# A change to a kernel

A Trainium2 kernel in raw Bass. Each change is traced through the code before it is run; then its result is given, and at the end why.

## The inputs

From the reference program:

~~~python
kernel_name = 'mk_adaln_d2_jaxref_r8_d8a1b7'
~~~

The reference program's inputs, by name, type and shape:

~~~text
L0_attn_x: float32 [2, 1024, 128]
L0_attn_Wq: float32 [128, 128]
L0_attn_bq: float32 [128]
L0_attn_Wk: float32 [128, 128]
L0_attn_bk: float32 [128]
L0_attn_Wv: float32 [128, 128]
L0_attn_bv: float32 [128]
L0_attn_Wo: float32 [128, 128]
L0_attn_bo: float32 [128]
L0_attn_alpha: float32 []
L0_ffn_ln1_w: float32 [128]
L0_ffn_ln1_b: float32 [128]
L0_ffn_ln2_w: float32 [128]
L0_ffn_ln2_b: float32 [128]
L0_ffn_smha_sim: float32 [128, 8]
L0_ffn_smha_gates: float32 [8]
L0_ffn_q_proj: float32 [8, 128, 128]
L0_ffn_k_proj: float32 [8, 128, 128]
L0_ffn_v_proj: float32 [8, 128, 128]
L0_ffn_o_proj: float32 [8, 128, 128]
L0_ffn_moe_sim: float32 [128, 8]
L0_ffn_moe_gates: float32 [8]
L0_ffn_w1: float32 [8, 128, 128]
L0_ffn_w2: float32 [8, 128, 128]
L0_c: float32 [2, 128]
L0_wmod: float32 [128, 768]
L1_attn_W_in: float32 [128, 512]
L1_attn_W_conv: float32 [256, 1, 4]
L1_attn_b_conv: float32 [256]
L1_attn_W_x: float32 [256, 33]
L1_attn_W_dt: float32 [1, 256]
L1_attn_b_dt: float32 [256]
L1_attn_W_out: float32 [256, 128]
L1_attn_A_log: float32 [256, 16]
L1_attn_D: float32 [256]
L1_ffn_gate_w: float32 [8, 128]
L1_ffn_gate_bias: float32 [8]
L1_ffn_Wu: float32 [8, 512, 128]
L1_ffn_bu: float32 [8, 512]
L1_ffn_Wd: float32 [8, 128, 512]
L1_ffn_bd: float32 [8, 128]
L1_ffn_sWu: float32 [512, 128]
L1_ffn_sbu: float32 [512]
L1_ffn_sWd: float32 [128, 512]
L1_ffn_sbd: float32 [128]
L1_c: float32 [2, 128]
L1_wmod: float32 [128, 768]
~~~

## The kernel

This version passes the check below. Parts that the changes do not touch are left out, as marked.

~~~python
from collections import namedtuple
from contextlib import ExitStack
import numpy as np
import concourse.bass as bass
from concourse import mybir
F32 = mybir.dt.float32
BF16 = mybir.dt.bfloat16
ALU = mybir.AluOpType
ACT = mybir.ActivationFunctionType
AX = mybir.AxisListType
P = 128
B, T, D = 2, 1024, 128
N = B * T
SUP = 512
NSUP = N // SUP
SUPB = T // SUP
NBLK = N // P
BLKS = SUP // P
NH, HD = 16, 8
HG = 4
NG = NH // HG
QB = T // P
E = 8
DI, DS, KC = 256, 16, 4
# ... lines 25 to 30 left out
NPART = 3
TERMS = NPART * NPART - 1
STACK = TERMS * HD
PRIMED = 1
def columns(parts):
    at, out = 0, {}
# ... lines 37 to 53 left out
def semaphores(sem, prefix, names):
    return namedtuple("Semaphores", names)(*[sem(prefix + name) for name in names])
class Steps:
    def __init__(self, sem):
        self.sem, self.count = sem, 0
    def on(self, engine):
        def step(ins):
            self.count += 1
            ins.then_inc(self.sem, 1)
            engine.wait_ge(self.sem, self.count)
        return step
def apart(engine):
    engine.nop(nofuse=True)
def prime(engine, *sems, count=PRIMED):
    for sem in sems:
        engine.nop(nofuse=True).then_inc(sem, count)
def build(nc, att_in, ffn_in, l1_in, row_in, x_in, out):
    ctx = ExitStack()
    with ctx:
        def sb(name, shape, dt=F32):
            return ctx.enter_context(nc.sbuf_tensor(name, shape, dt))
        def sem(name):
            return ctx.enter_context(nc.semaphore(name))
        m = Shared()
        m.nc, m.sem, m.out = nc, sem, out
        m.xC = sb("xC", [P, N])
# ... lines 80 to 89 left out
        m.sel_e = sb("sel_e", [NPART * E, E, P], BF16)
# ... lines 91 to 96 left out
        m.rwT = sb("rwT", [NPART * E, N], BF16)
        m.sel_n = sb("sel_n", [NPART * 2 * DS, 2 * DS, P], BF16)
        m.arena = sb("arena", [P, 25552])
        m.bank = [ctx.enter_context(nc.psum_tensor(f"bank{i}", [P, 2 * SUP], F32)) for i in range(4)]
        m.qk_parts = nc.dram_tensor("qk_parts", [2, NPART, D, N], BF16).ap()
        m.att_in, m.ffn_in, m.l1_in, m.row_in, m.x_in = att_in, ffn_in, l1_in, row_in, x_in
        m.dve = Steps(sem("dve_step"))
        m.act = Steps(sem("act_step"))
        m.pool = Steps(sem("pool_step"))
        m.att_loaded, m.ffn_loaded, m.l1_loaded = sem("att_loaded"), sem("ffn_loaded"), sem("l1_loaded")
        m.ln = semaphores(sem, "ln_", ("raw_T", "var", "std", "norm", "out_T"))
        m.gt = semaphores(sem, "gate_", ("sq", "simsq", "simstd", "sim", "logits", "saved", "turned", "act_out", "act_in", "split",
                                        "splitT"))
        m.ln_calls = m.gt_calls = 0
        def a(name):
            at, w = ATT_COLS[name]
            return m.att[:, at:at + w]
        def f(name):
            at, w = FFN_COLS[name]
            return m.ffn[:, at:at + w]
        def l(name):
            at, w = L1_COLS[name]
            return m.late[:, at:at + w]
        def r(name):
            at, w = ROW_COLS[name]
            return m.row[:, at:at + w]
        m.a, m.f, m.l, m.r = a, f, l, r
        ar = m.arena
# ... lines 125 to 131 stand in the diff
        feed_forward(m)
        mixer(m)
        experts(m)
# ... lines 135 to 141 stand in the diff
        def _(sp):
            sp.dma_start(m.att[:, :], m.att_in).then_inc(m.att_loaded, 16)
            sp.dma_start(m.row[:, :], m.row_in.partition_broadcast(P)).then_inc(m.att_loaded, 16)
            sp.dma_start(m.xC[:, :], m.x_in).then_inc(m.att_loaded, 16)
            sp.dma_start(m.ffn[:, :], m.ffn_in).then_inc(m.ffn_loaded, 16)
            sp.wait_ge(m.att_loaded, 48)
        @block.gpsimd
        def _(pool):
            step = m.pool.on(pool)
            nc.gpsimd.memset(m.ident[:, :], 0.0)
            nc.gpsimd.memset(m.causal[:, :], 0.0)
            nc.gpsimd.memset(m.sel_e[:, :, :], 0.0)
            nc.gpsimd.memset(m.ones[:, :], 1.0)
            nc.gpsimd.memset(m.eps, EPS)
            nc.gpsimd.memset(vaug[:, :, :, HD:HD + 1], 1.0)
            step(nc.gpsimd.memset(m.small[:, 3:4], 0.0))
            (nc.gpsimd.iota(decay[:, :], pattern=[[1, 2 * T - P]], base=-(T - P), channel_multiplier=-1,
                                allow_small_or_imprecise_dtypes=True)).then_inc(lag_ready, 1)
# ... lines 160 to 163 left out
            for part in range(NPART):
# ... lines 165 to 173 left out
        def _(dve):
            dve.wait_ge(m.att_loaded, 48)
            nc.vector.tensor_scalar(m.small[:, 0:1], m.r("alpha"), -1.0, None, ALU.mult).then_inc(negalpha, 1)
        @block.scalar
        def _(act):
            act.wait_ge(lag_ready, 1)
            step = m.act.on(act)
            step(nc.scalar.activation(decay[:, :], decay[:, :], ACT.Abs))
            act.wait_ge(negalpha, 1)
            nc.scalar.activation(decay[:, :], decay[:, :], ACT.Exp, scale=m.small[:, 0:1])
            nc.scalar.activation(m.rowg[:, 0:2 * E], m.row[:, ROW_COLS["smha_gates"][0]:ROW_COLS["smha_gates"][0] + 2 * E],
                                 ACT.Sigmoid)
def modulation(m):
    nc = m.nc
    silu_ready, mod_summed = m.sem("silu_ready"), m.sem("mod_summed")
# ... lines 189 to 191 left out
    with nc.Block() as block:
        @block.scalar
        def _(act):
            nc.scalar.activation(silu_c, m.a("c"), ACT.Silu).then_inc(silu_ready, 1)
        @block.tensor
        def _(pe):
            pe.wait_ge(silu_ready, 1)
            for layer in range(2):
                w = m.a(f"wmod{layer}")
                for j in range(6):
                    at = (layer * 6 + j) * B
                    mm = nc.tensor.matmul(ps[:, at:at + B], w[:, j * D:(j + 1) * D],
                                          silu_c[:, layer * B:(layer + 1) * B], start=True, stop=True)
            mm.then_inc(mod_summed, 1)
        @block.vector
        def _(dve):
            step = m.dve.on(dve)
            dve.wait_ge(mod_summed, 1)
            step(nc.vector.tensor_copy(m.mod[:, :], ps[:, 0:W]))
            step(nc.vector.tensor_scalar(m.gsign[:, :], m.mod[:, :], 0.0, 2.0, ALU.is_ge, ALU.mult))
            step(nc.vector.scalar_tensor_tensor(out=m.gate[:, :], in0=m.mod[:, :], scalar=-1.0, in1=m.mod[:, :],
                                                op0=ALU.mult, op1=ALU.max))
            step(nc.vector.tensor_scalar(m.gate[:, :], m.gate[:, :], 0.25, None, ALU.max))
            step(nc.vector.scalar_tensor_tensor(out=m.gate[:, :], in0=m.gsign[:, :], scalar=-1.0, in1=m.gate[:, :],
                                                op0=ALU.add, op1=ALU.mult))
            step(nc.vector.tensor_scalar(m.gsign[:, :], m.mod[:, :], 1.0, None, ALU.add))
            step(nc.vector.tensor_scalar(m.small[:, 1:2], m.a("bq"), float(HD) ** -0.5, None, ALU.mult))
    def column(tile, layer, j, b):
        at = (layer * 6 + j) * B + b
        return tile[:, at:at + 1]
# ... lines 222 to 228 stand in the diff
    c4, c1 = call * NSUP, call * NBLK
    t0 = tmp
    xn = m.arena[:, t0:t0 + NSUP * SUP].rearrange("p (s j c) -> p s j c", s=NSUP, j=BLKS)
    t1 = t0 + NSUP * SUP
    stats = m.arena[:, t1:t1 + 96].rearrange("p (k c) -> p k c", c=6)
    mv = m.arena[:, t1 + 96:t1 + 128].rearrange("p (k c) -> p k c", c=2)
    std = m.small[:, 8:8 + NBLK]
    rstd = m.small[:, 24:24 + NBLK]
# ... lines 237 to 242 stand in the diff
                for j in range(BLKS):
                    at = s * SUP + j * P
                    mm = nc.tensor.transpose(raw(s)[:, j * P:(j + 1) * P], src[:, at:at + P], m.ident[:, :])
                mm.then_inc(ln.raw_T, 1)
            for s in range(NSUP):
                pe.wait_ge(ln.norm, c4 + s + 1)
                for j in range(BLKS):
                    mm = nc.tensor.transpose(back(s)[:, j * P:(j + 1) * P], xn[:, s, j, :], m.ident[:, :])
                mm.then_inc(ln.out_T, 1)
        @block.vector
        def _(dve):
            step = m.dve.on(dve)
            def statistics(s):
                dve.wait_ge(ln.raw_T, c4 + s + 1)
                for j in range(BLKS):
                    ins = nc.vector.bn_stats(stats[:, s * BLKS + j, :], raw(s)[:, j * P:(j + 1) * P])
                step(ins)
# ... lines 260 to 277 left out
        def _(act):
            for s in range(NSUP):
                k0 = s * BLKS
                act.wait_ge(ln.var, c4 + s + 1)
                nc.scalar.activation(std[:, k0:k0 + BLKS], mv[:, k0:k0 + BLKS, 1], ACT.Sqrt,
                                     bias=m.eps[:, 0:1]).then_inc(ln.std, 1)
            for s in range(NSUP):
                act.wait_ge(ln.out_T, c4 + s + 1)
                nc.scalar.activation(dst(s), back(s), ACT.Identity, bias=bias(s), scale=scale(s))
def attention_tiles(m):
    ar = m.arena
    t = Shared()
    at = 0
    def take(width):
        nonlocal at
        at += width
        return ar[:, at - width:at]
    t.qpair = take(2 * 2 * T // 2).bitcast(BF16).rearrange("p (u h q) -> p u h q", u=2, h=2)
    t.weighted = take(4 * T).rearrange("p (u k) -> p u k", u=4)
    t.probsT = take(2 * HG * QB * P).rearrange("p (u h k q) -> p u h k q", u=2, h=HG, k=QB)
    t.vstat = take(2 * QB * HG * 32).rearrange("p (u k h c) -> p u k h c", u=2, k=QB, h=HG)
    m.heads_end = at
    t.kpad = take(2 * HG * T // 2).bitcast(BF16).rearrange("p (u h k) -> p u h k", u=2, h=HG)
    t.vaug = take(NBLK * NH * (HD + 1)).rearrange("p (k h c) -> p k h c", k=NBLK, h=NH)
    t.decay = take(2 * T - P)
# ... lines 303 to 308 stand in the diff
    s_first, s_second, s_third = m.sem("part1_ready"), m.sem("part2_ready"), m.sem("part3_ready")
    s_rest, s_qk_free, s_v_free = m.sem("rest_ready"), m.sem("qk_free"), m.sem("v_free")
    parts_stored = m.sem("parts_stored")
    base = N
    full = [m.arena[:, base + i * N:base + (i + 1) * N] for i in range(2)]
    rest = [m.arena[:, base + (2 + i) * N:base + (3 + i) * N] for i in range(2)]
    all_parts = m.arena[:, base + 4 * N:base + 4 * N + 2 * NPART * N // 2].bitcast(BF16).rearrange(
# ... lines 316 to 322 stand in the diff
        @block.tensor
        def _(pe):
            for s in range(NSUP):
                if s >= 2:
                    pe.wait_ge(s_qk_free, 2 * (s - 1))
                    pe.wait_ge(s_v_free, s - 1)
                nc.tensor.matmul(half(m.bank[0], s), m.a("wq"), sup(hC, s), start=True, stop=True).then_inc(s_q, 1)
                nc.tensor.matmul(half(m.bank[1], s), m.a("wk"), sup(hC, s), start=True, stop=True).then_inc(s_k, 1)
                for j in range(BLKS):
                    at = s * SUP + j * P
                    mm = nc.tensor.matmul(half(m.bank[2], s)[:, j * P:(j + 1) * P], hC[:, at:at + P], m.a("wv"),
                                          start=True, stop=True)
                mm.then_inc(s_v, 1)
        @block.scalar
        def _(act):
            for s in range(NSUP):
                act.wait_ge(s_q, s + 1)
                nc.scalar.activation(sup(full[0], s), half(m.bank[0], s), ACT.Identity, bias=m.small[:, 1:2],
                                     scale=float(HD) ** -0.5)
                nc.scalar.activation(sup(parts[0][0], s), half(m.bank[0], s), ACT.Identity, bias=m.small[:, 1:2],
                                     scale=float(HD) ** -0.5).then_inc(s_qk_free, 1)
                act.wait_ge(s_k, s + 1)
                nc.scalar.activation(sup(full[1], s), half(m.bank[1], s), ACT.Identity, bias=m.a("bk"))
                nc.scalar.activation(sup(parts[1][0], s), half(m.bank[1], s), ACT.Identity,
                                     bias=m.a("bk")).then_inc(s_qk_free, 1)
                for i in range(2):
                    act.wait_ge(s_rest, 2 * s + i + 1)
                    nc.scalar.activation(sup(parts[i][1], s), sup(rest[i], s), ACT.Copy).then_inc(s_second, 1)
        @block.vector
        def _(dve):
            for s in range(NSUP):
                for i in range(2):
                    dve.wait_ge(s_qk_free, 2 * s + i + 1)
                    nc.vector.tensor_tensor(sup(rest[i], s), sup(full[i], s), sup(parts[i][0], s),
                                            ALU.subtract).then_inc(s_rest, 1)
                dve.wait_ge(s_v, s + 1)
                nc.vector.tensor_copy(
                    t.vaug[:, s * BLKS:(s + 1) * BLKS, :, 0:HD].rearrange("p k h c -> p (k h) c"),
                    half(m.bank[2], s).rearrange("p (k c) -> p k c", c=HD)).then_inc(s_v_free, 1)
                for i in range(2):
                    dve.wait_ge(s_second, 2 * s + i + 1)
                    nc.vector.tensor_tensor(sup(parts[i][2], s), sup(rest[i], s), sup(parts[i][1], s),
# ... lines 365 to 374 stand in the diff
                step(nc.gpsimd.affine_select(out=m.sel_n[:, :, :], in_=m.sel_n[:, :, :], compare_op=ALU.not_equal, fill=1.0,
                                             base=-part * 2 * DS, pattern=[[-1, 2 * DS], [0, P]], channel_multiplier=1))
        @block.sync
        def _(sp):
            for s in range(NSUP):
                sp.wait_ge(s_third, 2 * (s + 1))
                for i in range(2):
                    sp.dma_start(m.qk_parts[i].rearrange("a d t -> d a t")[:, :, s * SUP:(s + 1) * SUP],
                                 all_parts[:, i, :, s * SUP:(s + 1) * SUP]).then_inc(parts_stored, 16)
            sp.wait_ge(parts_stored, 16 * 2 * NSUP)
# ... lines 385 to 392 stand in the diff
    turnA, turnB = m.bank[2][:, 0:SUP], m.bank[2][:, SUP:2 * SUP]
# ... lines 394 to 400 stand in the diff
            steps(g)
        steps(GROUPS - 1)
# ... lines 403 to 411 stand in the diff
                        for a in range(NPART):
# ... lines 413 to 425 stand in the diff
            pool.wait_ge(z.tiles_zeroed, 1)
            def steps(g):
                vg = t.vaug[:, bass.ds(((g >> 2) & (B - 1)) * QB, QB), bass.ds((g & (NG - 1)) * HG, HG), :]
                for i in range(QB):
                    n = QB * g + i
                    for u in range(HG):
                        k = HG * n + u
                        if i == 0 and u == 2:
                            after(pool, z.pv_done, n - 1)
                            apart(pool)
                            nc.gpsimd.tensor_copy(t.vstat[:, 0, :, :, 0:HD + 1], vg).then_inc(z.v_early, 1)
                        if i == 2 and u == 2:
                            after(pool, z.pv_done, n - 2)
                            apart(pool)
                            nc.gpsimd.tensor_copy(t.vstat[:, 1, :, :, 0:HD + 1], vg).then_inc(z.v_late, 1)
                        slot = k_slot(i, u)
                        after(pool, z.weighted, k + 1)
                        after(pool, z.exped, k - 7)
                        apart(pool)
                        nc.gpsimd.tensor_scalar(negm[:, slot:slot + 1], rowmax[:, slot:slot + 1], -1.0, None,
                                                ALU.mult).then_inc(z.negmax, 1)
            every_group(pool, steps)
        @block.tensor
# ... lines 449 to 456 stand in the diff
                                          t.qpair[:, g & 1, u // 2, i * P:(i + 1) * P],
                                          t.kpad[:, g & 1, u, h * SUP:(h + 1) * SUP], start=True, stop=True)
                mm.then_inc(z.scored, 1)
            def turn(g, i, u):
                k = HG * (QB * g + i) + u
                after(pe, z.exped, k + 1)
                for turned, bank, copied, k0 in ((z.turnedA, turnA, z.copiedA, 0), (z.turnedB, turnB, z.copiedB, KB)):
                    after(pe, copied, k)
                    for j in range(KB):
                        mm = nc.tensor.transpose(bank[:, j * P:(j + 1) * P], t.weighted[:, u, (k0 + j) * P:(k0 + j + 1) * P],
                                                 m.ident[:, :])
                    mm.then_inc(turned, 1)
            def values(g, i, u):
                n, par = QB * g + i, i % 2
                if u == 0:
                    after(pe, z.copiedA, HG * (n + 1))
                    after(pe, z.copiedB, HG * (n + 1))
                    if i == QB - 1:
                        after(pe, z.v_late, g + 1)
                    elif i == 0:
                        after(pe, z.v_early, g + 1)
                    after(pe, z.raw_saved, n - 1)
                for kb in (2 * u, 2 * u + 1):
                    for h in range(HG):
                        mm = nc.tensor.matmul(pv[par][32 * h:32 * (h + 1), :], t.vstat[:, i // (QB - 1), kb, h, :],
                                              t.probsT[:, par, h, kb, :], start=(kb == 0), stop=(kb == QB - 1))
                if u == HG - 1:
                    mm.then_inc(z.pv_done, 1)
            def steps(g):
                first, last = type(g) is int and g == 0, type(g) is int and g == GROUPS - 1
                for i in range(QB):
                    for u in range(HG):
# ... lines 489 to 502 left out
            for u in range(HG):
                values(GROUPS - 1, QB - 1, u)
        @block.vector
        def _(dve):
            def copy_a(g, i, u):
                n, par = QB * g + i, i % 2
                if u == 0:
                    after(dve, z.pv_done, n - 1)
                after(dve, z.turnedA, HG * n + u + 1)
                nc.vector.tensor_copy(t.probsT[:, par, u, 0:KB, :].rearrange("p k q -> p (k q)"), turnA).then_inc(z.copiedA, 1)
            def steps(g):
                for i in range(QB):
                    for u in range(HG):
                        k, slot = HG * (QB * g + i) + u, k_slot(i, u)
                        after(dve, z.turnedB, k - 3)
                        after(dve, z.scored, k + 1)
                        start = (QB - 1 - i) * P
                        apart(dve)
                        nc.vector.tensor_tensor_reduce(t.weighted[:, u, :], score[u % 2][:, :],
                                                       t.decay[:, start:start + T], 1.0, NEG, ALU.mult, ALU.max,
# ... lines 523 to 527 left out
                        elif not (type(g) is int and g == 0):
                            copy_a(g - 1, QB - 1, u + 2)
            every_group(dve, steps)
            copy_a(GROUPS - 1, QB - 1, HG - 2)
            copy_a(GROUPS - 1, QB - 1, HG - 1)
        @block.scalar
        def _(act):
            def copy_b(g, i, u):
                n, par = QB * g + i, i % 2
                if u == 0:
                    after(act, z.pv_done, n - 1)
                after(act, z.turnedB, HG * n + u + 1)
                nc.scalar.activation(t.probsT[:, par, u, KB:QB, :].rearrange("p k q -> p (k q)"), turnB,
                                     ACT.Copy).then_inc(z.copiedB, 1)
            def save(g, i):
                n = QB * g + i
                after(act, z.pv_done, n + 1)
                nc.scalar.activation(t.raw[:, n, :], pv[i % 2], ACT.Copy).then_inc(z.raw_saved, 1)
            def steps(g):
                first = type(g) is int and g == 0
                for i in range(QB):
                    for u in range(HG):
                        k, slot = HG * (QB * g + i) + u, k_slot(i, u)
                        after(act, z.negmax, k + 1)
                        nc.scalar.activation(t.weighted[:, u, :], t.weighted[:, u, :], ACT.Exp,
                                             bias=negm[:, slot:slot + 1]).then_inc(z.exped, 1)
# ... lines 554 to 561 left out
            copy_b(GROUPS - 1, QB - 1, HG - 1)
            save(GROUPS - 1, QB - 2)
            save(GROUPS - 1, QB - 1)
def k_slot(i, u):
    return (HG * i + u) % 8
def unit_before(g, i, u, do):
    if u:
        do(g, i, u - 1)
    elif i:
        do(g, i - 1, HG - 1)
    elif not (type(g) is int and g == 0):
        do(g - 1, QB - 1, HG - 1)
def after(engine, sem, count):
    if type(count) is not int:
        engine.wait_ge(sem, count)
    elif count > 0:
        engine.wait_ge(sem, count)
def attention_output(m):
    nc, t = m.nc, attention_tiles(m)
    names = ("turned", "rec", "normed", "turned_back", "biased", "wo_summed", "wo_biased", "x_added")
    z = semaphores(m.sem, "ao_", names)
    rec = m.arena[:, 0:2 * NH].rearrange("p (u h) -> p u h", u=2)
    on = m.arena[:, 64:64 + 4 * D].rearrange("p (u c) -> p u c", u=4)
    oC = m.arena[:, 1024:1024 + N]
    yC = m.arena[:, 1024 + N:1024 + N + 2 * SUP].rearrange("p (u c) -> p u c", u=2)
    raw_bank = lambda k: m.bank[0][:, (k % 2) * SUP:(k % 2 + 1) * SUP]
    half = lambda tile, s: tile[:, (s % 2) * SUP:(s % 2 + 1) * SUP]
    with nc.Block() as block:
        @block.tensor
        def _(pe):
# ... lines 592 to 599 left out
            def back(k):
# ... lines 601 to 604 left out
                mm = nc.tensor.transpose(half(m.bank[1], s)[:, j * P:(j + 1) * P], on[:, k % 4, :], m.ident[:, :])
# ... lines 606 to 618 left out
        def _(dve):
            for k in range(NBLK):
                raw = raw_bank(k).rearrange("p (h c) -> p h c", c=32)
                dve.wait_ge(z.turned, k + 1)
                nc.vector.reciprocal(rec[:, k % 2, :], raw[:, :, HD]).then_inc(z.rec, 1)
# ... lines 624 to 626 left out
                nc.vector.tensor_tensor(on[:, k % 4, :].rearrange("p (h c) -> p h c", c=HD), raw[:, :, 0:HD],
                                        rec[:, k % 2, :].unsqueeze(2).broadcast_to([P, NH, HD]), ALU.mult).then_inc(z.normed, 1)
            for s in range(NSUP):
                xs = m.xC[:, s * SUP:(s + 1) * SUP]
# ... lines 631 to 634 left out
        def _(act):
            for s in range(NSUP):
                act.wait_ge(z.turned_back, BLKS * (s + 1))
                nc.scalar.activation(oC[:, s * SUP:(s + 1) * SUP], half(m.bank[1], s), ACT.Identity,
                                     bias=m.a("bv")).then_inc(z.biased, 1)
                act.wait_ge(z.wo_summed, s + 1)
                if s >= 2:
                    act.wait_ge(z.x_added, s - 1)
                nc.scalar.activation(yC[:, s % 2, :], half(m.bank[2], s), ACT.Identity,
                                     bias=m.a("bo")).then_inc(z.wo_biased, 1)
# ... lines 645 to 658 left out
    step(nc.vector.scalar_tensor_tensor(out=rest, in0=first, scalar=NEG, in1=score, op0=ALU.mult, op1=ALU.add))
# ... lines 660 to 669 left out
def turned_parts(m, s):
    return m.bank[s].bitcast(BF16)[0:NPART * E, 0:SUP]
# ... lines 672 to 678 left out
def copy_weights(m, act, call, also=None):
    for s in range(NSUP):
        act.wait_ge(m.gt.splitT, call * NSUP + s + 1)
        m.nc.scalar.activation(m.rwT[:, s * SUP:(s + 1) * SUP], turned_parts(m, s), ACT.Copy)
        if also is not None:
            m.nc.scalar.activation(also[:, s * SUP:(s + 1) * SUP], turned_parts(m, s), ACT.Copy)
def gate_products(m, pe, nC, weights, sq, call):
    nc, g = m.nc, m.gt
    wide = m.bank[0][:, 0:SUP]
    for s in range(NSUP):
        mm = nc.tensor.matmul(wide[TILE * s:TILE * (s + 1), :], weights, nC[:, s * SUP:(s + 1) * SUP], start=True,
                              stop=sq is None)
    if sq is not None:
# ... lines 692 to 705 left out
def similarity_gating(m, nC, sim, gates, tmp):
# ... lines 707 to 709 left out
    at = 0
# ... lines 711 to 714 left out
    sq = take(N)
# ... lines 716 to 720 left out
    parts = take(NPART * KE // 2).bitcast(BF16).rearrange("p (k a e) -> p k a e", k=NBLK, a=NPART)
# ... lines 722 to 727 left out
    with nc.Block() as block:
        @block.scalar
        def _(act):
            for s in range(NSUP):
                nc.scalar.activation(sq[:, s * SUP:(s + 1) * SUP], nC[:, s * SUP:(s + 1) * SUP], ACT.Square).then_inc(g.sq, 1)
            act.wait_ge(g.simsq, 2 * call + 2)
            nc.scalar.activation(simstd, simss, ACT.Sqrt).then_inc(g.simstd, 1)
            save_products(m, act, call)
            act.wait_ge(g.turned, call + 1)
            nc.scalar.activation(std.rearrange("p (s j) -> p s j", j=BLKS), by_token(m)[:, :, :, E],
                                 ACT.Sqrt).then_inc(g.act_out, 1)
            nc.scalar.preload_act_table(ACT.Exp)
            act.wait_ge(g.act_in, call + 1)
            nc.scalar.activation(rw, gated, ACT.Exp).then_inc(g.act_out, 1)
            copy_weights(m, act, call)
        @block.tensor
        def _(pe):
            pe.wait_ge(g.simsq, 2 * call + 1)
            nc.tensor.matmul(simss, m.ones[:, :], simsq, start=True, stop=True).then_inc(g.simsq, 1)
            pe.wait_ge(g.sim, call + 1)
            gate_products(m, pe, nC, simn, sq, call)
            turn_weights(m, pe, parts, call)
        @block.vector
        def _(dve):
            step = m.dve.on(dve)
# ... lines 753 to 779 left out
def feed_forward(m):
    ar = m.arena
    at = 0
# ... lines 783 to 786 left out
    m.nC, m.hC, m.qT, m.kT, m.vS, m.aC = (take(N) for _ in range(6))
    tmp = ar[:, at:ar.shape[1]]
    sup = lambda tile: (lambda s: tile[:, s * SUP:(s + 1) * SUP])
    layer_norm(m, m.xC, sup(m.hC), lambda s: m.scale1(0, 4, s), lambda s: m.shift(0, 3, s), tmp=at)
    load_layer1(m)
    layer_norm(m, m.hC, sup(m.nC), lambda s: m.a("ln1w"), lambda s: m.a("ln1b"), tmp=at)
# ... lines 793 to 796 left out
    layer_norm(m, m.hC, sup(m.nC), lambda s: m.a("ln2w"), lambda s: m.a("ln2b"), tmp=at)
    similarity_gating(m, m.nC, m.a("moe_sim"), m.rowg[:, E:2 * E], tmp)
    routed_mlp(m, tmp)
def load_layer1(m):
    with m.nc.Block() as block:
        @block.sync
        def _(sp):
            sp.dma_start(m.late[:, :], m.l1_in).then_inc(m.l1_loaded, 16)
            sp.wait_ge(m.ffn_loaded, 16)
def spread(m, out, e, s):
    return m.nc.tensor.matmul(out, m.sel_e[:, e, :], m.rwT[:, bass.ds(s * SUP, SUP)], start=True, stop=True)
def routed_projections(m, tmp):
    nc = m.nc
    names = ("spread", "scaled", "used", "q_done", "k_done", "v_done", "q_free", "k_free", "v_free")
    z = semaphores(m.sem, "rp_", names)
# ... lines 812 to 868 left out
        def _(act):
            prime(act, z.q_free, z.k_free)
            with act.Fori(0, PAIRS) as p2:
                for par in range(2):
                    s = 2 * p2 + par
                    act.wait_ge(z.q_done, s + 1)
                    apart(act)
                    nc.scalar.activation(m.qT[:, bass.ds(s * SUP, SUP)], acc(0, par), ACT.Copy).then_inc(z.q_free, 1)
                    act.wait_ge(z.k_done, s + 1)
                    apart(act)
                    nc.scalar.activation(m.kT[:, bass.ds(s * SUP, SUP)], acc(1, par), ACT.Copy).then_inc(z.k_free, 1)
def causal_attention(m, tmp):
    nc = m.nc
    names = ("scored", "maxed", "negmax", "exped", "normed", "turned", "copied", "summed", "saved", "masked")
    z = semaphores(m.sem, "ca_", names)
# ... lines 884 to 887 left out
    scale = float(D) ** -0.5
# ... lines 889 to 895 left out
    with nc.Block() as block:
        @block.tensor
        def _(pe):
            def scores(n):
# ... lines 900 to 905 left out
                mm.then_inc(z.scored, 1)
# ... lines 907 to 934 left out
        def _(dve):
            def top(n):
                i = n % QB
                w = (i + 1) * P
                dve.wait_ge(z.scored, n + 1)
# ... lines 940 to 944 left out
                nc.vector.tensor_scalar(nm[:, n % 2:n % 2 + 1], mx[:, n % 2:n % 2 + 1], -scale, None,
                                        ALU.mult).then_inc(z.negmax, 1)
            step = m.dve.on(dve)
# ... lines 948 to 957 left out
        def _(act):
            def exps(n):
# ... lines 960 to 963 left out
                nc.scalar.activation(p[:, n % 2, 0:w], score(n)[:, 0:w], ACT.Exp, bias=nm[:, n % 2:n % 2 + 1],
                                     scale=scale, accum_out=l[:, n % 2:n % 2 + 1]).then_inc(z.exped, 1)
# ... lines 966 to 982 left out
def routed_output(m, tmp):
    nc = m.nc
    names = ("spread", "scaled", "used", "added")
    z = semaphores(m.sem, "ro_", names)
# ... lines 987 to 991 left out
    with nc.Block() as block:
# ... lines 993 to 1013 left out
        def _(dve):
            prime(dve, z.scaled, z.added)
            with dve.Fori(0, PAIRS) as p2:
                for par in range(2):
# ... lines 1018 to 1026 left out
                    h = m.hC[:, bass.ds(s * SUP, SUP)]
                    nc.vector.tensor_tensor(h, h, acc(par), ALU.add).then_inc(z.added, 1)
def routed_mlp(m, tmp):
    nc = m.nc
    names = ("up", "gelu", "spread", "scaled", "used", "summed", "added")
    z = semaphores(m.sem, "rm_", names)
# ... lines 1033 to 1040 left out
    with nc.Block() as block:
# ... lines 1042 to 1065 left out
        def _(act):
            prime(act, z.gelu)
            nc.scalar.preload_act_table(ACT.Gelu)
            with act.Fori(0, PAIRS) as p2:
                for par in range(2):
                    s = 2 * p2 + par
                    for e in range(E):
                        act.wait_ge(z.scaled, PRIMED + E * s + max(0, e - XB + 1))
                        act.wait_ge(z.up, E * s + e + 1)
                        nc.scalar.activation(ge[:, e % XB, :], up[e % 2], ACT.Gelu).then_inc(z.gelu, 1)
        @block.vector
        def _(dve):
            prime(dve, z.scaled, z.added)
            with dve.Fori(0, PAIRS) as p2:
                for par in range(2):
# ... lines 1081 to 1089 left out
                    nc.vector.tensor_tensor(yh[:, par, :], acc(par), m.hC[:, bass.ds(s * SUP, SUP)],
# ... lines 1091 to 1093 left out
                    x = m.xC[:, bass.ds(s * SUP, SUP)]
                    nc.vector.scalar_tensor_tensor(out=x, in0=yh[:, par, :], scalar=m.gate[:, bass.ds(5 * B + p2, 1)], in1=x,
                                                   op0=ALU.mult, op1=ALU.add).then_inc(z.added, 1)
def mixer(m):
# ... lines 1098 to 1100 left out
    at = 0
# ... lines 1102 to 1109 left out
    t.xs, t.sz, t.dt, t.u = (halves(take(HALVES * N)) for _ in range(4))
# ... lines 1111 to 1116 left out
    t.stack = fr[0:NPART * 2 * DS, 2048:2048 + N // 2].bitcast(BF16)
    t.Cs = fr[:, 3072:3072 + 2 * T].rearrange("p (u t) -> p u t", u=2)
    t.wtap = t.scratch[:, 0:KC * DI].rearrange("p (k d) -> p k d", k=KC)
    t.tmp = 2 * N
    mixer_constants(m, t)
    layer_norm(m, m.xC, lambda s: t.hP[:, s // SUPB, PAD + (s % SUPB) * SUP:PAD + (s % SUPB + 1) * SUP],
               lambda s: m.scale1(1, 1, s), lambda s: m.shift(1, 0, s), tmp=t.tmp + 4096)
# ... lines 1124 to 1127 left out
def mixer_constants(m, t):
    nc = m.nc
    exped = m.sem("a_exped")
    with nc.Block() as block:
        @block.gpsimd
        def _(pool):
            nc.gpsimd.memset(t.hP[:, :, 0:t.PAD], 0.0)
        @block.scalar
        def _(act):
            act.wait_ge(m.l1_loaded, 16)
            nc.scalar.activation(t.A, m.l("a_log"), ACT.Exp).then_inc(exped, 1)
        @block.vector
        def _(dve):
            dve.wait_ge(m.l1_loaded, 16)
            for k in range(KC):
                nc.vector.tensor_tensor(t.wtap[:, k, :], m.l("w_in")[:, 0:DI], m.r("w_conv")[:, k * DI:(k + 1) * DI],
                                        ALU.mult)
            for h in range(HALVES):
                nc.vector.tensor_copy(t.wrep[:, h * P:(h + 1) * P],
                                      m.l("w_x")[:, h * (2 * DS + 1):h * (2 * DS + 1) + 1].broadcast_to([P, P]))
                nc.vector.tensor_scalar(t.diag[:, h * P:(h + 1) * P], m.ident[:, :], m.l("dskip")[:, h:h + 1], None,
                                        ALU.mult)
            dve.wait_ge(exped, 1)
            nc.vector.tensor_scalar(t.A, t.A, -1.0, None, ALU.mult)
def mixer_input(m, t):
    nc = m.nc
    z = semaphores(m.sem, "mi_", ("x_done", "z_done", "freed"))
    ps = lambda i, par: m.bank[i][:, par * SUP:(par + 1) * SUP]
    with nc.Block() as block:
# ... lines 1157 to 1173 left out
        def _(act):
            prime(act, z.freed)
            nc.scalar.preload_act_table(ACT.Silu)
            with act.Fori(0, B) as b:
                for par in range(SUPB):
                    s = b * SUPB + par
                    for h in range(HALVES):
                        act.wait_ge(z.x_done, HALVES * s + h + 1)
                        apart(act)
                        nc.scalar.activation(t.xs[:, h, bass.ds(s * SUP, SUP)], ps(h, par), ACT.Silu,
                                             bias=m.l("b_conv")[:, h:h + 1]).then_inc(z.freed, 1)
# ... lines 1185 to 1189 left out
def mixer_steps(m, t):
    nc = m.nc
    names = ("dt_raw", "affine", "abs", "logged", "bc_done", "first", "rest", "second", "third", "dt_free")
    z = semaphores(m.sem, "ms_", names)
# ... lines 1194 to 1199 left out
    with nc.Block() as block:
# ... lines 1201 to 1242 left out
        def _(act):
            nc.scalar.preload_act_table_set("natural_log_exp_and_others")
            for s in range(NSUP):
                par = s % 2
                d = t.dt[:, :, s * SUP:(s + 1) * SUP]
                step = m.act.on(act)
# ... lines 1249 to 1252 left out
                step(nc.scalar.activation(v[:, par], v[:, par], ACT.Exp, scale=-1.0))
                nc.scalar.activation(v[:, par], v[:, par], ACT.Ln, bias=m.ones[:, 0:1]).then_inc(z.logged, 1)
# ... lines 1255 to 1257 left out
def selective_scan(m, t):
# ... lines 1259 to 1261 left out
    z = semaphores(m.sem, "ss_", names)
# ... lines 1263 to 1267 left out
    with nc.Block() as block:
# ... lines 1269 to 1316 left out
        def _(act):
            prime(act, z.c_saved, count=AHEAD)
            nc.scalar.preload_act_table(ACT.Exp)
            for b in range(B):
                with act.Fori(0, PAIRS) as mm_:
                    for par in range(2):
                        n = 2 * mm_ + par
                        k = b * DS + n
                        for h in range(HALVES):
                            act.wait_ge(z.scanned, AHEAD + 2 * k - 1 + h)
                            apart(act)
                            nc.scalar.activation(t.dA[:, h, :], t.dt[:, h, b * T:(b + 1) * T], ACT.Exp,
                                                 scale=t.A[:, bass.ds(h * DS + n, 1)]).then_inc(z.decayed, 1)
# ... lines 1330 to 1363 left out
        def _(pool):
            prime(pool, z.weighted, z.y_added, count=AHEAD)
            for b in range(B):
                with pool.Fori(0, PAIRS) as mm_:
                    for par in range(2):
                        k = b * DS + 2 * mm_ + par
                        for h in range(HALVES):
                            g = t.g[:, par, h, :]
                            pool.wait_ge(z.c_saved, AHEAD + k + 1)
                            pool.wait_ge(z.scanned, AHEAD + 2 * k + h + 1)
                            nc.gpsimd.tensor_tensor(g, g, t.Cs[:, par, :], ALU.mult).then_inc(z.weighted, 1)
def mixer_output(m, t):
    nc = m.nc
    z = semaphores(m.sem, "mo_", ("summed", "added"))
    with nc.Block() as block:
        @block.tensor
        def _(pe):
            for s in range(NSUP):
                for h in range(HALVES):
                    mm = nc.tensor.matmul(m.bank[s][:, 0:SUP], m.l("w_out")[:, h * D:(h + 1) * D],
                                          t.sz[:, h, s * SUP:(s + 1) * SUP], start=(h == 0), stop=(h == HALVES - 1))
                mm.then_inc(z.summed, 1)
        @block.vector
        def _(dve):
            for s in range(NSUP):
                x = m.xC[:, s * SUP:(s + 1) * SUP]
                dve.wait_ge(z.summed, s + 1)
                nc.vector.scalar_tensor_tensor(out=x, in0=m.bank[s][:, 0:SUP], scalar=m.gated(1, 2, s), in1=x,
                                               op0=ALU.mult, op1=ALU.add).then_inc(z.added, 1)
def experts(m):
    ar = m.arena
    m.hC = ar[:, 0:N]
    layer_norm(m, m.xC, lambda s: m.hC[:, s * SUP:(s + 1) * SUP], lambda s: m.scale1(1, 4, s), lambda s: m.shift(1, 3, s),
               tmp=N)
    top_two_gating(m, ar[:, N:ar.shape[1]])
    expert_sums(m, ar[:, N:ar.shape[1]])
def top_two_gating(m, tmp):
# ... lines 1401 to 1403 left out
    m.rwTf = m.ffn[0:NPART * E, 0:N]
    KE = NBLK * E
    at = 0
# ... lines 1407 to 1412 left out
    parts = take(NPART * KE // 2).bitcast(BF16).rearrange("p (k a e) -> p k a e", k=NBLK, a=NPART)
    top_tmp = take(6 * KE)
    ke = lambda v: v.rearrange("p (k e) -> p k e", e=E)
    with nc.Block() as block:
        @block.tensor
        def _(pe):
            pe.wait_ge(g.sim, call + 1)
            gate_products(m, pe, m.hC, gw, None, call)
            turn_weights(m, pe, parts, call)
        @block.scalar
        def _(act):
            nc.scalar.preload_act_table(ACT.Sigmoid)
            save_products(m, act, call)
            act.wait_ge(g.act_in, call + 1)
            nc.scalar.activation(sc, sc, ACT.Sigmoid).then_inc(g.act_out, 1)
            copy_weights(m, act, call, also=m.rwTf)
        @block.vector
        def _(dve):
            step = m.dve.on(dve)
# ... lines 1432 to 1434 left out
            bias = m.r("gate_bias").unsqueeze(1).unsqueeze(1).broadcast_to([P, NSUP, BLKS, E])
            nc.vector.tensor_tensor(sc.rearrange("p (s j e) -> p s j e", s=NSUP, j=BLKS), by_token(m)[:, :, :, 0:E], bias,
# ... lines 1437 to 1446 left out
def expert_sums(m, tmp):
    nc = m.nc
    names = ("up", "gelu", "spread", "scaled", "used", "biased", "added", "stored", "sbd")
    z = semaphores(m.sem, "ex_", names)
# ... lines 1451 to 1465 left out
    with nc.Block() as block:
        @block.tensor
        def _(pe):
            prime(pe, z.used)
            with pe.Fori(0, PAIRS) as p2:
                for par in range(2):
                    s = 2 * p2 + par
                    base = CH * s
                    h = m.hC[:, bass.ds(s * SUP, SUP)]
# ... lines 1475 to 1479 left out
                    nc.tensor.matmul(acc(par), m.l("bd")[0:NPART * E, :], m.rwTf[:, bass.ds(s * SUP, SUP)], start=True, stop=False)
# ... lines 1481 to 1493 left out
        def _(act):
            prime(act, z.gelu)
            nc.scalar.preload_act_table(ACT.Gelu)
            with act.Fori(0, PAIRS) as p2:
                for par in range(2):
                    s = 2 * p2 + par
                    base = CH * s
                    for c in range(CH):
                        act.wait_ge(z.scaled, PRIMED + base + max(0, c - XB + 1))
                        act.wait_ge(z.up, base + c + 1)
                        nc.scalar.activation(ge[:, c % XB, :], up[c % XB], ACT.Gelu, bias=up_b(c)).then_inc(z.gelu, 1)
# ... lines 1505 to 1507 left out
                    nc.scalar.activation(yb[:, par, :], acc(par), ACT.Identity, bias=sbd).then_inc(z.biased, 1)
        @block.vector
        def _(dve):
            prime(dve, z.scaled, z.added)
            nc.vector.tensor_scalar(sbd, m.l("sbd"), SHARED, None, ALU.mult).then_inc(z.sbd, 1)
            def finish(s, par, p2):
                dve.wait_ge(z.biased, s + 1)
                apart(dve)
                x = m.xC[:, bass.ds(s * SUP, SUP)]
# ... lines 1517 to 1535 left out
        def _(sp):
            for s in range(NSUP):
                sp.wait_ge(z.added, PRIMED + s + 1)
                sp.dma_start(m.out[:, s * SUP:(s + 1) * SUP], m.xC[:, s * SUP:(s + 1) * SUP]).then_inc(z.stored, 16)
            sp.wait_ge(z.stored, 16 * NSUP)
def packed(inputs):
# ... lines 1542 to 1552 left out
    bd = np.concatenate([g["L1_ffn_bd"]] * NPART + [np.zeros((P - NPART * E, D), np.float32)])
# ... lines 1554 to 1564 left out
    return {"att_w": side(ATT_COLS, att), "ffn_w": side(FFN_COLS, ffn), "l1_w": side(L1_COLS, l1),
            "row_w": side(ROW_COLS, row).reshape(1, -1),
            "x_channels": np.ascontiguousarray(g["L0_attn_x"].reshape(N, D).T)}
def kernel(**inputs):
# ... lines 1569 to 1573 left out
    out = nc.dram_tensor("out_channels", (P, N), F32, kind="ExternalOutput").ap()
# ... lines 1575 to 1577 left out
~~~

## The check

Each version is built for the chip and then run in the instruction-level simulator with its race detector on. The run must end, and the outputs must be finite and agree with the reference within bounds. A version can fail by a data race, a semaphore race, a deadlock, NaN or inf, wrong values, a read of memory that it has not written, or a refusal by the build. The simulator fills memory that was never written with NaN and refuses most reads of bytes that still belong to an earlier tile.

## Change 1, to the kernel above

~~~diff
--- before.py
+++ after.py
@@ -125,7 +125,8 @@
         load_and_constants(m)
         modulation(m)
         hC = ar[:, 0:N]
-        layer_norm(m, m.xC, lambda s: hC[:, s * SUP:(s + 1) * SUP], lambda s: m.scale1(0, 1, s), lambda s: m.shift(0, 0, s), tmp=2 * N)
+        layer_norm(m, m.xC, lambda s: hC[:, s * SUP:(s + 1) * SUP], lambda s: m.scale1(0, 1, s), lambda s: m.shift(0, 0, s), tmp=2 * N,
+                   meanwhile=lambda pool: zero_stacks(m, pool))
         head_projections(m, hC)
         decayed_attention(m)
         attention_output(m)
@@ -135,7 +136,8 @@
 def load_and_constants(m):
     nc = m.nc
     zeroed, lag_ready, negalpha = m.sem("zeroed"), m.sem("lag_ready"), m.sem("negalpha")
-    vaug, decay = attention_tiles(m).vaug, attention_tiles(m).decay
+    t = attention_tiles(m)
+    vaug, decay = t.vaug, t.decay
     m.decay_ready = m.sem("decay_ready")
     with nc.Block() as block:
         @block.sync
@@ -222,7 +224,7 @@
     m.scale1 = lambda layer, j, s: column(m.gsign, layer, j, s // SUPB)
     m.shift = lambda layer, j, s: column(m.mod, layer, j, s // SUPB)
     m.gated = lambda layer, j, s: column(m.gate, layer, j, s // SUPB)
-def layer_norm(m, src, dst, scale, bias, tmp):
+def layer_norm(m, src, dst, scale, bias, tmp, meanwhile=None):
     nc, ln = m.nc, m.ln
     call = m.ln_calls
     m.ln_calls += 1
@@ -237,6 +239,10 @@
     raw = lambda s: m.bank[s // 2][:, (s % 2) * SUP:(s % 2 + 1) * SUP]
     back = lambda s: m.bank[2 + s // 2][:, (s % 2) * SUP:(s % 2 + 1) * SUP]
     with nc.Block() as block:
+        if meanwhile is not None:
+            @block.gpsimd
+            def _(pool):
+                meanwhile(pool)
         @block.tensor
         def _(pe):
             for s in range(NSUP):
@@ -303,6 +309,10 @@
     assert at <= ar.shape[1], at
     t.raw = m.late[:, 0:B * NG * QB * P].rearrange("p (n q) -> p n q", q=P)
     return t
+def zero_stacks(m, pool):
+    t, step = attention_tiles(m), m.pool.on(pool)
+    step(m.nc.gpsimd.memset(t.kpad[0:STACK, :, 1:HG:2, :], 0.0))
+    step(m.nc.gpsimd.memset(t.kpad[STACK:P, :, 0:HG:2, :], 0.0))
 def head_projections(m, hC):
     nc, t = m.nc, attention_tiles(m)
     s_q, s_k, s_v = m.sem("q_summed"), m.sem("k_summed"), m.sem("v_summed")
@@ -316,7 +326,6 @@
         "p (i a t) -> p i a t", i=2, a=NPART)
     parts = [[all_parts[:, i, j, :] for j in range(NPART)] for i in range(2)]
     assert base + 4 * N + 2 * NPART * N // 2 <= m.heads_end
-    zeroed = m.sem("kpad_zeroed")
     sup = lambda tile, s: tile[:, s * SUP:(s + 1) * SUP]
     half = lambda tile, s: tile[:, (s % 2) * SUP:(s % 2 + 1) * SUP]
     with nc.Block() as block:
@@ -365,10 +374,6 @@
                                             ALU.subtract).then_inc(s_third, 1)
         @block.gpsimd
         def _(pool):
-            nc.gpsimd.memset(t.kpad[0:STACK, :, 1:HG:2, :], 0.0).then_inc(zeroed, 1)
-            pool.wait_ge(zeroed, 1)
-            nc.gpsimd.memset(t.kpad[STACK:P, :, 0:HG:2, :], 0.0).then_inc(zeroed, 1)
-            pool.wait_ge(zeroed, 2)
             step = m.pool.on(pool)
             step(nc.gpsimd.memset(m.sel_n[:, :, :], 0.0))
             for part in range(NPART):
@@ -385,8 +390,9 @@
 def decayed_attention(m):
     nc, t = m.nc, attention_tiles(m)
     names = ("scored", "weighted", "negmax", "exped", "turnedA", "turnedB", "copiedA", "copiedB", "pv_done",
-             "raw_saved", "v_early", "v_late", "group_loaded", "tiles_zeroed")
+             "raw_saved", "v_early", "v_late", "tiles_zeroed")
     z = semaphores(m.sem, "att_", names)
+    head_loaded = [m.sem(f"att_head_loaded{h}") for h in range(HG)]
     negm = m.small[:, 8:16]
     rowmax = m.small[:, 16:24]
     score = [m.bank[0], m.bank[1]]
@@ -394,7 +400,7 @@
     pv = [m.bank[3][:, 0:P], m.bank[3][:, SUP:SUP + P]]
     KB = QB // 2
     GROUPS = B * NG
-    LOADED = 16 * HG * 2 * NPART
+    LOADED = 16 * 2 * NPART
     def every_group(engine, steps):
         steps(0)
         with engine.Fori(1, GROUPS - 1) as g:
@@ -403,9 +409,13 @@
     with nc.Block() as block:
         @block.sync
         def _(sp):
-            def load(g):
+            for g in range(GROUPS):
                 b, hg, u = g // NG, g % NG, g % 2
+                if g >= 2:
+                    sp.wait_ge(z.scored, HG * QB * (g - 1))
                 for head in range(HG):
+                    if g:
+                        sp.wait_ge(head_loaded[head], LOADED * g)
                     j, w = head // 2, head % 2
                     for i, tile in enumerate((t.qpair[:, u, j, :], t.kpad[:, u, head, :])):
                         src = m.qk_parts[i][:, :, b * T:(b + 1) * T].rearrange("a (h d) t -> h a d t", d=HD)[hg * HG + head]
@@ -413,13 +423,7 @@
                             n = NPART if a < NPART - 1 else NPART - 1
                             at = w * STACK + a * NPART * HD
                             rows = src[a].unsqueeze(0).broadcast_to([n, HD, T]) if i == 0 else src[0:n]
-                            sp.dma_start(tile[at:at + n * HD], rows).then_inc(z.group_loaded, 16)
-            for g in range(GROUPS):
-                if g >= 2:
-                    sp.wait_ge(z.scored, HG * QB * (g - 1))
-                if g:
-                    sp.wait_ge(z.group_loaded, LOADED * g)
-                load(g)
+                            sp.dma_start(tile[at:at + n * HD], rows).then_inc(head_loaded[head], 16)
         @block.gpsimd
         def _(pool):
             nc.gpsimd.memset(t.vstat[:, :, :, :, :], 0.0).then_inc(z.tiles_zeroed, 1)
@@ -449,8 +453,9 @@
         def _(pe):
             def scores(g, i, u):
                 n = QB * g + i
-                if i == 0 and u == 0:
-                    after(pe, z.group_loaded, LOADED * (g + 1))
+                if i == 0:
+                    for head in (u, u + 1) if u % 2 == 0 else (u,):
+                        after(pe, head_loaded[head], LOADED * (g + 1))
                 after(pe, z.weighted, HG * n + u - 1)
                 for h in range(2):
                     mm = nc.tensor.matmul(score[u % 2][:, h * SUP:(h + 1) * SUP],
~~~

### Trace

1. The hunks in order.
   - The first `layer_norm` call gains `meanwhile`, which calls `zero_stacks`.
   - `load_and_constants` binds `t = attention_tiles(m)` once and takes `vaug` and `decay` from it.
   - `layer_norm` takes `meanwhile=None` and, if it is given, opens a gpsimd stream in its block.
   - `zero_stacks` is new: two memsets of `t.kpad`, each passed to a step on semaphore `pool_step`.
   - `head_projections` loses `kpad_zeroed`, the two memsets and their two waits.
   - `decayed_attention` drops `group_loaded`, adds four semaphores `att_head_loaded0..3`, and sets `LOADED = 16 * 2 * NPART`.
   - The sync loop waits and increments per head.
   - PE `scores` waits per head when `i == 0`.

2. Where does `kpad` lie, and does anything live there during the first layer norm? In fp32 columns: `qpair` takes 2\*2\*1024/2 = 2048 (0..2048), `weighted` 4096 (..6144), `probsT` 2\*4\*8\*128 = 8192 (..14336), `vstat` 2\*8\*4\*32 = 2048 (..16384). `kpad` takes 2\*4\*1024/2 = 4096, so 16384..20480. `vaug` takes 2304 (..22784) and `decay` 1920 (..24704). The layer norm has `dst` = `hC` at 0..2048, and with `tmp=2 * N` = 4096 its `xn` is 4096..6144, its `stats` 6144..6240 and its `mv` 6240..6272. Its `std` and `rstd` are in `m.small`, its source is `m.xC`, and its banks are PSUM. None of these meets 16384..20480.

3. Do the zeros survive until attention? `head_projections` runs in between. `base` = 2048, `full` is 2048..6144, `rest` 6144..10240, and `all_parts` starts at 2048 + 8192 = 10240 and is 6144 wide, ending at 16384. The assert against `m.heads_end` (16384) holds with equality, so the last bf16 of `all_parts` is the one below `kpad`. Its DVE writes to `t.vaug` start at 20480. Nothing printed writes `kpad` before the loads, so the zeros stand.

4. Are the right bytes zeroed? STACK = 8\*8 = 64. Odd heads (`1:HG:2`) are zeroed in partitions 0..63, even heads (`0:HG:2`) in 64..127, for both slots. The loads put head `w = head % 2` at `at = w * STACK + a * 24`: a=0 covers 24 rows, a=1 24 rows, a=2 16 rows, 64 in all. Head 0 fills 0..63, head 1 fills 64..127. Each `kpad` tile is thus half loaded and half zero, and no byte is left unwritten. The expressions are those of the removed memsets, SBUF operands on GpSimd, which the Trainium skill's GPSIMD page lists as a memset target engine.

5. Does `pool_step` stay consistent? `Steps.count` is shared and rises as instructions are built. `zero_stacks` raises it by two, each with an attached increment and a wait on the new count by the pool itself. `load_and_constants` stepped earlier; `head_projections` makes a new `m.pool.on(pool)` later, whose closure uses the same counter. Only the pool increments it, and each step waits before the next, so a wait names exactly one increment. The waits removed with the old memsets (`zeroed` 1 and 2) are replaced by these step waits. After the second one the memsets have landed, before the pool leaves the layer-norm block.

6. Does a name go missing? The printed and diffed lines of `head_projections` use `zeroed` only where it is removed. `z.group_loaded` appears in the sync stream and in `scores`, both rewritten. The left-out lines of the PE, DVE and scalar `steps` stand outside the diff and give no printed use of it. `zero_stacks` uses `m.nc` and `m.pool`, both set in `build`; the lambda is called within `build`. The net number of semaphores is +4 −2 = +2. The printed name lists come to about 125, against the 256 on the core, of which some are reserved.

7. Sync stream by numbers. GROUPS = 2\*4 = 8, LOADED = 96. Each head of a group issues 2 tiles × 3 parts = 6 DMAs of 16, which is 96.
   - g=0: no waits, 6 DMAs on each of four semaphores; each reaches 96.
   - g=1: before head 0, `head_loaded[0] >= 96`, and likewise for the others; loads into slot 1.
   - g=2: `scored >= 32`, that is HG\*QB\*1, all of group 0 scored, then slot 0 is overwritten; head waits at 192.
   - g=7: `scored >= 192`, six groups (0..5) scored, slot 1 is free; head waits at 672.
   
   The pool, DVE and scalar parts do not touch the `head_loaded` semaphores.

8. Can a PE wait be met by the wrong increments? The Trainium skill's DMA page warns that two DMAs sharing one semaphore can fill each other's count. Here the six DMAs of one head and group share one, and the waits are only at full multiples of 96. The next group's six for that head are issued only after `wait_ge(head_loaded[head], LOADED * g)`, so before 96\*(g+1) is reached no increment of group g+1 exists. The threshold is met only when all six have landed. A late PE wait that finds a higher count is still true.

9. Does `scores` wait for every tile it reads? It reads `qpair[..., u // 2, ...]`, which holds both heads of the pair, and `kpad[..., u, ...]`.
   - u=0 waits heads 0 and 1: `qpair` half 0 is complete and `kpad` 0 is loaded.
   - u=1 waits head 1 again, a true wait.
   - u=2 waits heads 2 and 3.
   - u=3 waits head 3.
   
   For u=1 and u=3, the other head of the pair was waited for at u−1, which precedes it in the PE stream. The calls lie in left-out lines, but `z.scored` counts units in that order in the DVE's `scored >= k + 1`. For i ≥ 1, all four waits have passed. Had u=0 waited only for head 0, the zero rows of `kpad` 0 would multiply unlanded `qpair` rows; the tuple `(u, u + 1)` excludes this.

10. Can it stall? Sync waits on its own earlier DMAs and on `scored` of two groups back; PE waits on loads of the current group. For g=2, group 0's scoring needs only group-0 loads, already issued. In the `Fori`, g is a register expression, `after` takes the non-int branch, and `i`, `u` stay Python ints, so the list of heads is static. The calls `steps(0)` and `steps(GROUPS - 1)` use ints. No cycle appears.

11. Weighing. No suspicion led to a failure. The riskiest new accesses are the early `kpad` memsets and the u=0 matmul that reads a `qpair` half shared by two heads. The first is closed by the 16384 boundary and the step waits, the second by `for head in (u, u + 1) if u % 2 == 0 else (u,)`. The forecast is that the version passes; the remainder of doubt is in the left-out lines.

Verdict before the run: it passes the check (chance of passing: 93 in 100).

### Result

The version passed the check.

## Why change 1 passed

A near version deadlocked:

~~~text
DeadlockException: Deadlock detected!
simulate(): machine quiescent with 17 timeline(s) still parked — deadlock:
  core 0 I-1298: parked on SemWait { wait: SyncWait { sync_type: semaphore, id: 151, ant_name: Some("att_head_loaded0"), wait_mode: sem_ge_imm, wait_value: Some(384), wait_reg: None }, receive_overhead_ns: 12 }
  core 0 I-3823: parked on SemWait { wait: SyncWait { sync_type: semaphore, id: 138, ant_name: Some("att_scored"), wait_mode: sem_ge_imm, wait_value: Some(1), wait_reg: None }, receive_overhead_ns: 11 }
[cut]
~~~

From that version to this one:

~~~diff
--- before.py
+++ after.py
@@ -401,5 +401,5 @@
     KB = QB // 2
     GROUPS = B * NG
-    LOADED = 16 * HG * 2 * NPART
+    LOADED = 16 * 2 * NPART
     def every_group(engine, steps):
         steps(0)
~~~

Each `head_loaded[head]` must be waited for at a count its own DMAs reach. One head and group issue two tiles times three parts, six DMAs of 16, so 96. `LOADED = 16 * 2 * NPART` gives 96, so both `sp.wait_ge(head_loaded[head], LOADED * g)` and `after(pe, head_loaded[head], LOADED * (g + 1))` name a count that is reached.

The near version kept `HG` in the constant, 384, the old total for all four heads on one semaphore. After group 0 each per-head semaphore holds 96. Both the sync wait at g=1 and the first PE wait at g=0 then ask for 384. The message shows 384 on `att_head_loaded0`; which stream I-1298 belongs to is not named, and both would stall. I-3823, parked on `att_scored` at 1, likely the vector stream, follows from no scoring.

The deciding rule comes from the code: a threshold must be a count that the increments to that semaphore reach. That the wait must be for the full count is the Trainium skill's DMA page; the sync wait before the next group also keeps its increments from filling in.

The early `kpad` memsets stay at columns 16384 to 20480, beyond the layer norm's printed buffers and `all_parts`. No chip run is shown.

The trace in hindsight. The forecast was right. Steps 7 and 8 decided it: 96 per head and group, waited at 96 multiples, recounted and confirmed. Step 6's "printed name lists come to about 125" is off: the printed names come to 118, since the scan's list is left out; the limit argument is unaffected as far as printed. The arena sums in steps 2 and 3 hold on recount. Step 9 took the order of `scores` calls from left-out lines, and step 6 rested on left-out uses; the pass settles both for the simulator.

To carry over. When one counting semaphore is split into one per head, recount every threshold, producer and consumer, from the DMAs that increment each new semaphore, and check that each wait covers every tile its reader shares.
